# Graph diffusion through matrix powers, then edge attention with layer norms

A Trainium2 kernel in raw Bass, and a series of changes to it. Each change is traced through the code, then its result is given.

The kernel takes the 16 batch elements in four chunks of four; `chunks` runs the body for chunk 0, loops over chunks 1 to 3, and ends with a tail. A body computes the diffusion of its own chunk and, from chunk 1 on, also the attention and layer norms of the chunk before. Sync loads x and stores the output, GpSimd splits x into a high and a low part, TensorE multiplies in three passes over such pairs, the scalar engine copies high parts out of PSUM, and VectorE forms low parts and does the statistics. The eight PSUM banks are `left` (two), `yps` (four) and `att` (two). Every hand-over between engines is ordered by a hand-written semaphore whose count grows over the whole run.

## The inputs

The reference program's inputs, by name, type and shape:

~~~text
x: float32 [16, 512, 128]
adj: float32 [512, 512]
L0_gnn_alpha_train: float32 [512]
L0_gnn_w: float32 [128, 128]
L0_gnn_d: float32 [128]
L0_gnn_fc_in_w: float32 [128, 128]
L0_gnn_fc_in_b: float32 [128]
L1_gnn_W_lin: float32 [128, 128]
L1_gnn_W_val: float32 [128, 128]
L1_gnn_a: float32 [4, 32]
L1_gnn_W_out: float32 [128, 128]
L1_gnn_src: int32 [256]
L1_gnn_dst: int32 [256]
~~~

## The kernel

This version passes the check below. Parts that the changes do not touch are left out, as marked.

~~~python
from contextlib import ExitStack
from math import comb
import concourse.bass as bass
from concourse import mybir
F32 = mybir.dt.float32
F32R = mybir.dt.float32r
I32 = mybir.dt.int32
U32 = mybir.dt.uint32
ALU = mybir.AluOpType
ACT = mybir.ActivationFunctionType
P = 128
STEPS = 8
DT = 1.0 / STEPS
LN_EPS = 1e-5
LOG_EPS = 1e-8
LRELU = 0.2
LOWEST = -3.0e38
BABY = 3
def graph_kernel(nc, x, adj, alpha, w, d, fc_w, fc_b, W_lin, W_val, a, W_out, src, dst, out):
    B, N, D = x.shape
    H, DH = a.shape
    E = src.shape[0]
    NT = N // P
    ET = E // P
    CB = 512 // D
    CHUNKS = B // CB
    W = CB * D
    BH = CB * H
    K = STEPS + 1
    assert D == P and H * DH == D and N == 512 and W == 512 and 2 * E == 512 and K == BABY * BABY
    S_JOB, OUT_JOB, LEFT_JOBS = 2 * CB, 2 * CB + NT, 2 * CB + 2 * NT
    PAIRS = NT // 2
    R_JOBS = CB * PAIRS
    SM = 8
# ... lines 35 to 38 left out
    with ctx:
        def sb(name, shape, dt=F32):
            return ctx.enter_context(nc.sbuf_tensor(name, shape, dt))
        def sem(name):
            return ctx.enter_context(nc.semaphore(name))
# ... lines 44 to 116 left out
        def urow(s):
            return urows[:, s, :]
        def r_k(k):
            return rf[:, k % BABY, k // BABY, :]
        left = [ctx.enter_context(nc.psum_tensor(f"left{i}", [P, 512], F32)) for i in range(2)]
        yps = ctx.enter_context(nc.psum_tensor("yps", [P, 4, 512], F32))
        att = [ctx.enter_context(nc.psum_tensor(f"att{i}", [P, 512], F32)) for i in range(2)]
# ... lines 124 to 127 left out
        dve_step = sem("dve_step")
        exp_alpha = sem("exp_alpha")
        keys_ranked = sem("keys_ranked")
        rows_sorted, rows_copied = sem("rows_sorted"), sem("rows_copied")
        idx_ready, adj_picked, logs = sem("idx_ready"), sem("adj_picked"), sem("logs")
        log_rep_ready, log_row_ready = sem("log_rep_ready"), sem("log_row_ready")
        w_turned, w_hi, wt_ready = sem("w_turned"), sem("w_hi"), sem("wt_ready")
        q_product, q_copied = sem("q_product"), sem("q_copied")
        m_ready, m_copied, r_done, r_hi, r_lo = sem("m_ready"), sem("m_copied"), sem("r_done"), sem("r_hi"), sem("r_lo")
        ones_ready = sem("ones_ready")
        half_ready, pn_scaled = sem("half_ready"), sem("pn_scaled")
        pn_ready, pn_hi, pn_lo = sem("pn_ready"), sem("pn_hi"), sem("pn_lo")
        pow_ready, pow_hi, pow_lo = sem("pow_ready"), sem("pow_hi"), sem("pow_lo")
        u_staged, u_ready, u_rows, u_turned = sem("u_staged"), sem("u_ready"), sem("u_rows"), sem("u_turned")
        u01_turned, u01_rows, c_turned = sem("u01_turned"), sem("u01_rows"), sem("c_turned")
        bias_ready = sem("bias_ready")
        x_loaded = sem("x_loaded")
        x_free = sem("x_free")
        x_slot, x_hi, x_lo = sem("x_slot"), sem("x_hi"), sem("x_lo")
        left_ready, left_free = sem("left_ready"), sem("left_free")
        left_hi = sem("left_hi")
        xt_ready, xt_hi, xt_free = sem("xt_ready"), sem("xt_hi"), sem("xt_free")
        y_ready, y_copied, y_free = sem("y_ready"), sem("y_copied"), sem("y_free")
        s_hi, s_lo = sem("s_hi"), sem("s_lo")
        ln_stats = [sem("ln1_stats"), sem("ln2_stats")]
        ln_halves = [sem("ln1_halves"), sem("ln2_halves")]
        ln_mean = [sem("ln1_mean"), sem("ln2_mean")]
        ln_var = [sem("ln1_var"), sem("ln2_var")]
# ... lines 156 to 169 left out
        def need(eng, s, value):
            if not isinstance(value, int) or value > 0:
                eng.wait_ge(s, value)
        def xt_bank(b):
            return att[(0, 1, 1, 1)[b]]
        def passes(h1, l1, h2, l2):
            return ((h1, h2), (h1, l2), (l1, h2))
        def chunks(eng, body, tail):
            body(0, False)
            with eng.Fori(1, CHUNKS) as c:
                body(c, True)
            tail(CHUNKS - 1)
        block = ctx.enter_context(nc.Block())
        @block.sync
        def _(sp):
            def load_x(c):
                for t in range(NT):
                    sp.dma_start(xraw[:, t, :].rearrange("p (b d) -> p b d", b=CB), x_v[c, t]).then_inc(x_loaded, 16)
            def reload_x(c):
                sp.wait_ge(xt_ready, CB * c)
                sp.sem_inc(x_free, 1)
                sp.wait_ge(x_lo, CB * c)
                sp.sem_inc(x_free, 1)
                load_x(c)
            def store(cc):
                for t in range(NT):
                    if isinstance(cc, int) and cc * NT + t == CHUNKS * NT - 1:
                        sp.wait_ge(ln_last[1], 1)
                    else:
                        sp.wait_ge(ln_done[1], NT * cc + t + 1)
                    sp.dma_start(out_v[cc, t], r2[:, t, :].rearrange("p (b d) -> p b d", b=CB)).then_inc(stored, 16)
                sp.wait_ge(stored, 16 * NT * (cc + 1))
                sp.sem_inc(tv_free, 1)
            for t in range(NT):
                sp.dma_start(pn[:, t, :], adj_v[t]).then_inc(adj_loaded, 16)
            load_x(0)
            for s, e in enumerate((src, dst)):
                sp.dma_start(rows_i[:, s * E:(s + 1) * E], e.rearrange("(o e) -> o e", o=1).broadcast_to([P, E])).then_inc(edges_loaded, 16)
                sp.dma_start(cols_i[:, 2 * s:2 * s + 2], e.rearrange("(t p) -> p t", p=P),
                             allow_slow_non_contiguous=True).then_inc(edges_loaded, 16)
            for i, m in enumerate((W_lin, W_val, W_out)):
                sp.dma_start(nat[:, 2 + i, :], m).then_inc(att_loaded, 16)
# ... lines 212 to 219 left out
        def _(pool):
            pool.memset(ident[:, :], 0.0).then_inc(const_step, 1)
            pool.wait_ge(const_step, 1)
            pool.affine_select(out=ident[:, :], in_=ident[:, :], compare_op=ALU.not_equal, fill=1.0,
                               base=0, pattern=[[-1, P]], channel_multiplier=1).then_inc(ident_ready, 1)
            pool.memset(headrow[:, :, :], 1.0).then_inc(const_step, 1)
            pool.iota(iota_row, pattern=[[1, N]], base=0, channel_multiplier=0,
                      allow_small_or_imprecise_dtypes=True).then_inc(consts, 1)
            pool.iota(iota_c, pattern=[[P, NT]], base=0, channel_multiplier=1,
                      allow_small_or_imprecise_dtypes=True).then_inc(consts, 1)
            pool.wait_ge(const_step, 2)
            heads = headrow[:, :, :].rearrange("q b (h e) -> q b h e", h=H)
            pool.affine_select(out=heads, in_=heads, compare_op=ALU.is_equal, fill=0.0,
                               base=0, pattern=[[-H, CB], [-1, H], [0, DH]], channel_multiplier=1).then_inc(consts, 1)
            pool.memset(nhalf[:, :], -0.5).then_inc(consts, 1)
            def split_x(c, b):
                if b >= 2 or not isinstance(c, int):
                    pool.wait_ge(left_ready, LEFT_JOBS * c + 2 * (b - 1) if b >= 2 else LEFT_JOBS * (c - 1) + 2 * (b + 3))
                pool.sem_inc(x_slot, 1)
                pool.tensor_copy(xh[:, b % 2, :, :], xraw[:, :, b * D:(b + 1) * D]).then_inc(x_hi, 1)
                pool.wait_ge(x_hi, CB * c + b + 1)
                pool.tensor_tensor(xl[:, b % 2, :, :], xraw[:, :, b * D:(b + 1) * D],
                                   xh[:, b % 2, :, :].bitcast(F32), ALU.subtract).then_inc(x_lo, 1)
            def rsqrt(k, cc, t, n):
                ts = slice(t, t + n)
                pool.wait_ge(ln_var[k], NT * cc + t + n)
                pool.tensor_tensor(rstd[:, k, ts, :], ve[:, k, ts, :], nhalf[:, 0:n, :], ALU.pow).then_inc(ln_rstd[k], n)
                pool.wait_ge(ln_rstd[k], NT * cc + t + n)
                pool.tensor_tensor(shift[:, k, ts, :], mean[:, k, ts, :], rstd[:, k, ts, :], ALU.mult).then_inc(ln_shift[k], n)
            def body(c, attend):
                head = not attend
                pool.wait_ge(x_loaded, 16 * NT * (c + 1))
                split_x(c, 0)
                if head:
                    for t in (1, 3):
                        pool.wait_ge(pn_hi, t + 1)
                        pool.tensor_tensor(pnl[:, t, :], pn[:, t, :], pnh[:, t, :].bitcast(F32), ALU.subtract).then_inc(pn_lo, 1)
                else:
                    rsqrt(0, c - 1, 0, 2)
                split_x(c, 1)
                if attend:
                    rsqrt(0, c - 1, 2, 2)
                split_x(c, 2)
                if head:
                    pool.wait_ge(idx_ready, 1)
                    adj_flat = adj.rearrange("n (m o) -> (n m) o", o=1)
                    for t in range(ET):
                        pool.indirect_dma_start(a_edge[:, t:t + 1], None, adj_flat,
                                                bass.IndirectOffsetOnAxis(ap=idx_u[:, t:t + 1], axis=0)).then_inc(adj_picked, 16)
                split_x(c, 3)
                if attend:
                    for p in range(2):
                        pool.wait_ge(av_hi, 2 * (c - 1) + p + 1)
                        pool.tensor_tensor(avl[:, 2 * p:2 * p + 2, :], vv[:, 2 * p:2 * p + 2, :],
                                           avh[:, 2 * p:2 * p + 2, :].bitcast(F32), ALU.subtract).then_inc(av_lo, 1)
                    rsqrt(1, c - 1, 0, 2)
                    rsqrt(1, c - 1, 2, 2)
            def tail(cc):
                for t in range(NT):
                    rsqrt(0, cc, t, 1)
                rsqrt(1, cc, 0, 2)
                rsqrt(1, cc, 2, 2)
            chunks(pool, body, tail)
        @block.scalar
        def _(act):
            col = "(p o) -> p o"
            act.dma_start(alpha_c, alpha.rearrange("(t p) -> p t", p=P), allow_slow_non_contiguous=True).then_inc(alpha_loaded, 16)
            act.dma_start(nat[:, 0, :], w).then_inc(gnn_loaded, 16)
            act.dma_start(nat[:, 1, :], fc_w).then_inc(gnn_loaded, 16)
            act.dma_start(d_c, d.rearrange(col, o=1)).then_inc(gnn_loaded, 16)
            act.dma_start(b_c, fc_b.rearrange(col, o=1)).then_inc(gnn_loaded, 16)
            act.wait_ge(ones_ready, 1)
            act.activation(small[:, 93:94], ones[:, 0:1], ACT.Exp)
            act.wait_ge(alpha_loaded, 16)
            act.activation(exp_c, alpha_c, ACT.Exp, scale=-1.0).then_inc(exp_alpha, 1)
            act.wait_ge(adj_loaded, 16 * NT)
            act.wait_ge(half_ready, 1)
            for t in range(PAIRS, NT):
                act.activation(pn[:, t, :], pn[:, t, :], ACT.Copy, scale=half_c[:, t:t + 1]).then_inc(pn_scaled, 1)
            for t in range(NT):
                act.wait_ge(pn_ready, t + 1)
                act.activation(pnh[:, t, :], pn[:, t, :], ACT.Copy).then_inc(pn_hi, 1)
            act.wait_ge(q_product, 1)
            act.activation(qp[:, 1, :], att[0][:, 2 * D:3 * D], ACT.Copy, scale=DT).then_inc(q_copied, 1)
            act.wait_ge(q_product, 2)
            act.activation(qp[:, 2, :], att[0][:, 3 * D:4 * D], ACT.Copy).then_inc(q_copied, 1)
            def power_hi(n, ph):
                for t in range(NT):
                    act.wait_ge(pow_ready, NT * n + t + 1)
                    act.activation(ph[:, t, :], yps[:, t, :], ACT.Copy).then_inc(pow_hi, 1)
            def xt_copy(c, b):
                need(act, y_ready, R_JOBS * c + PAIRS * (b - 1))
                act.wait_ge(xt_ready, CB * c + b + 1)
                act.activation(kth[:, b % 2, 0, :], xt_bank(b)[:, :], ACT.Copy).then_inc(xt_hi, 1)
            def baby_hi(c, b, j):
                act.wait_ge(left_ready, LEFT_JOBS * c + 2 * b + j)
                act.activation(kth[:, b % 2, j, :], left[(j - 1) % 2][:, :], ACT.Copy).then_inc(left_hi, 1)
            def normalise(k, cc, t, tiles):
                act.wait_ge(ln_shift[k], NT * cc + t + 1)
                for b in range(CB):
                    r = tiles[:, t, b * D:(b + 1) * D]
                    ins = act.activation(r, r, ACT.Identity, bias=shift[:, k, t, b:b + 1], scale=rstd[:, k, t, b:b + 1])
                ins.then_inc(ln_done[k], 1)
            def x1_copy(cc, t, hi=x1h):
                act.wait_ge(ln_done[0], NT * cc + t + 1)
                act.activation(hi[:, t, :], x1[:, t, :], ACT.Copy).then_inc(x1_hi, 1)
            def y_copy(c, b, p):
                act.wait_ge(y_ready, R_JOBS * c + PAIRS * b + p + 1)
                ps = yps[:, 2 * p:2 * p + 2, :]
                act.activation(y2h[:, 2 * p:2 * p + 2, b * D:(b + 1) * D], ps[:, :, 2 * D:3 * D], ACT.Copy)
                act.activation(y1[:, 2 * p:2 * p + 2, b * D:(b + 1) * D], ps[:, :, D:2 * D], ACT.Copy).then_inc(y_copied, 1)
            def gather_hi(cc, b, bank, slot):
                act.wait_ge(g_ready, CB * cc + b + 1)
                act.activation(slot, bank, ACT.Copy).then_inc(g_hi, 1)
            def lin(cc, p, q_bank, v_bank):
                if p == 0:
                    act.wait_ge(tv_free, cc + 1)
                act.wait_ge(lin_ready, 4 * cc + 2 * p + 1)
                act.activation(tt[:, 2 * p:2 * p + 2, :], q_bank[:, :].rearrange("p (b e) -> p b e", b=2),
                               ACT.Copy, scale=LRELU).then_inc(q_scaled, 1)
                act.wait_ge(lin_ready, 4 * cc + 2 * p + 2)
                act.activation(vv[:, 2 * p:2 * p + 2, :], v_bank[:, :].rearrange("p (b e) -> p b e", b=2),
                               ACT.Copy).then_inc(v_copied, 1)
            def exponential(cc):
                act.wait_ge(sm_step, SM * cc + 4)
                act.activation(smf[:, :], smg[:, :], ACT.Exp).then_inc(sm_exp, 1)
            def av_copy(cc, p):
                act.wait_ge(av_ready, 2 * cc + p + 1)
                act.activation(avh[:, 2 * p:2 * p + 2, :], vv[:, 2 * p:2 * p + 2, :], ACT.Copy).then_inc(av_hi, 1)
            def u_hi(cc, t):
                act.wait_ge(u2_ready, ET * cc + t + 1)
                act.activation(uh[:, t, :], att[t][:, :], ACT.Copy).then_inc(u2_hi, 1)
            def body(c, attend):
                head = not attend
                if head:
                    power_hi(0, p1h)
                    baby_hi(c, 0, 1)
                    act.wait_ge(q_product, 3)
                    act.activation(qp[:, 3:5, :].rearrange("p i e -> p (i e)"), att[1][:, 0:2 * D], ACT.Copy).then_inc(q_copied, 1)
                    power_hi(1, p2h)
                    act.wait_ge(q_product, 4)
                    act.activation(qp[:, 5:9, :].rearrange("p i e -> p (i e)"), att[0][:, :], ACT.Copy).then_inc(q_copied, 1)
                    baby_hi(c, 0, 2)
                    power_hi(2, p3h)
# ... lines 364 to 420 left out
                for t in range(NT):
                    act.wait_ge(left_free, LEFT_JOBS * c + S_JOB + t + 1)
                    act.activation(sh[:, t, :], y1[:, t, :], ACT.Copy).then_inc(s_hi, 1)
                if attend:
                    for t in range(NT):
                        normalise(1, c - 1, t, r2)
            def tail(cc):
# ... lines 428 to 430 left out
                act.wait_ge(ln_last[0], 1)
                act.activation(y2h[:, NT - 1, :], x1[:, NT - 1, :], ACT.Copy).then_inc(x1_hi, 1)
                for b in range(CB):
                    gather_hi(cc, b, yps[:, b, :], (gh[:, b, :] if b < 2 else kth[:, 0, b - 2, :]))
# ... lines 435 to 445 left out
        def _(pe):
            def flat(ap):
                return ap.rearrange("p i e -> p (i e)")
            def accumulate(out_ap, todo):
                for i, (l, r) in enumerate(todo):
                    mm = pe.matmul(out_ap, l, r, start=(i == 0), stop=(i == len(todo) - 1))
                return mm
            pe.wait_ge(ident_ready, 1)
            pe.wait_ge(gnn_loaded, 64)
            for i in range(2):
                mm = pe.transpose(att[0][:, i * D:(i + 1) * D], nat[:, i, :], ident[:, :])
            mm.then_inc(w_turned, 1)
            pe.wait_ge(pn_ready, NT)
            for t in range(NT):
                for n in range(NT):
                    mm = pe.transpose(yps[:, t, n * P:(n + 1) * P], pn[:, n, t * P:(t + 1) * P], ident[:, :])
                mm.then_inc(pow_ready, 1)
                if t == 1:
                    pe.wait_ge(wt_ready, 1)
                    pe.matmul(att[0][:, 2 * D:3 * D], wtd, wt, start=True, stop=True).then_inc(q_product, 1)
            pe.wait_ge(q_copied, 1)
            pe.matmul(att[0][:, 3 * D:4 * D], qp[:, 1, :], qp[:, 1, :], start=True, stop=True).then_inc(q_product, 1)
            def power(n, ph, pl):
                pe.wait_ge(pow_lo, NT * (n - 1))
                for t in range(NT):
                    cols = slice(t * P, (t + 1) * P)
                    accumulate(yps[:, t, :], [q for k in range(NT) for q in passes(
                        pnh[:, k, cols], pnl[:, k, cols], ph[:, k, :], pl[:, k, :])]).then_inc(pow_ready, 1)
            def u_step(s, ph, pl):
                pe.wait_ge(u_staged, s + 1)
                accumulate(att[1][:, :], [q for m in range(NT) for q in passes(
                    us_h[:, m, 0:P], us_l[:, m, 0:P], ph[:, m, :], pl[:, m, :])]).then_inc(u_ready, 1)
            def turn(s, n):
                pe.wait_ge(u_rows, s + 1)
                for t in range(NT):
                    mm = pe.matmul(att[0][:, n * t:n * t + n], urow(s)[0:n, t * P:(t + 1) * P], ident[0:n, 0:n], start=True, stop=True)
                mm.then_inc(u_turned, 1)
            def left_bank(c, job):
                need(pe, left_free, LEFT_JOBS * c + job - 1)
                return left[job % 2]
            def turn_x(c, b):
                for t in range(NT):
                    mm = pe.transpose(xt_bank(b)[:, t * P:(t + 1) * P], xraw[:, t, b * D:(b + 1) * D], ident[:, :])
                mm.then_inc(xt_ready, 1)
            def baby(c, b, j, ph, pl):
                pe.wait_ge(x_lo, CB * c + b + 1)
                accumulate(left_bank(c, 2 * b + j - 1)[:, :], [q for m in range(NT) for q in passes(
                    xh[:, b % 2, m, :], xl[:, b % 2, m, :], ph[:, m, :], pl[:, m, :])]).then_inc(left_ready, 1)
            def rights(c, b, p):
                if p == 0:
                    pe.wait_ge(xt_free, CB * c + b + 1)
                    pe.wait_ge(left_free, LEFT_JOBS * c + 2 * (b + 1))
                need(pe, y_free, R_JOBS * c + PAIRS * b + p - 1)
                for n in (2 * p, 2 * p + 1):
                    cols = slice(n * P, (n + 1) * P)
                    mm = accumulate(yps[:, n, 0:BABY * D], [q for j in range(BABY) for q in passes(
                        kth[:, b % 2, j, cols], ktl[:, b % 2, j, cols], rh[:, j, :], rl[:, j, :])])
                mm.then_inc(y_ready, 1)
            def giant(c, job, n, zh, zl, arrived, count):
                ps = left_bank(c, job)
                cols = slice(n * P, (n + 1) * P)
                for m in range(NT):
                    if n == 0 and count(m) is not None:
                        pe.wait_ge(arrived, count(m))
                    for i, (l, r) in enumerate(passes(p3h[:, m, cols], p3l[:, m, cols], zh[:, m, :], zl[:, m, :])):
                        mm = pe.matmul(ps[:, :], l, r, start=(m == 0 and i == 0), stop=(m == NT - 1 and i == 2))
                mm.then_inc(left_ready, 1)
            def gather(cc, b):
                cols = slice(b * D, (b + 1) * D)
                accumulate(att[b % 2][:, :], [(x[:, t, cols], pick[:, t, :]) for t in range(NT) for x in (x1h, x1l)]).then_inc(g_ready, 1)
            def lin(cc, p, hi, lo, banks):
                pe.wait_ge(g_lo, CB * cc + 2 * p + 2)
                for i in range(2):
                    cols = slice(i * E, (i + 1) * E)
                    accumulate(banks[i][:, :].rearrange("p (b e) -> p b e", b=2),
                               passes(wh[:, i, :], wl[:, i, :], hi[:, 0:2, cols], lo[:, 0:2, cols])).then_inc(lin_ready, 1)
            def scores(cc, bank):
                pe.wait_ge(q_leaky, 2 * (cc + 1))
                accumulate(bank, [(apad[:, b * BH:(b + 1) * BH], tt[:, b, :]) for b in range(CB)]).then_inc(score_ready, 1)
            def attention(cc, *banks):
                pe.wait_ge(sm_step, SM * (cc + 1))
                pe.wait_ge(v_copied, 2 * (cc + 1))
                for p in range(2):
                    for b in (2 * p, 2 * p + 1):
                        mm = pe.matmul(banks[p][:, (b % 2) * E:(b % 2 + 1) * E], headrow[:, b, :], sme[:, :], start=True, stop=True)
                    mm.then_inc(head_ready, 1)
            def u_tiles(cc):
                pe.wait_ge(av_lo, 2 * (cc + 1))
                for t in range(ET):
                    es = slice(t * P, (t + 1) * P)
                    for b in range(CB):
                        mm = accumulate(att[t][:, b * D:(b + 1) * D], passes(avh[:, b, es], avl[:, b, es], wh[:, 2, :], wl[:, 2, :]))
                    mm.then_inc(u2_ready, 1)
            def z_sums(cc, n, bank):
                if n == 0:
                    pe.wait_ge(u2_lo, ET * (cc + 1))
                cols = slice(n * P, (n + 1) * P)
                accumulate(bank, [(onesrc[:, t, cols], u[:, t, :]) for t in range(ET) for u in (uh, ul)]).then_inc(z_ready, 1)
            def s_tile(c, t):
                giant(c, S_JOB + t, t, y2h, y2l, y_free, lambda m: R_JOBS * c + R_JOBS - 1 + m // 2 if m % 2 == 0 else None)
            def out_tile(c, t):
                giant(c, OUT_JOB + t, t, sh, sl, s_lo, lambda m: NT * c + m + 1)
            def body(c, attend):
                head = not attend
                if attend:
                    out_tile(c - 1, 0)
                    pe.wait_ge(x_loaded, 16 * NT * (c + 1))
                    pe.wait_ge(z_sum, NT * (c - 1) + 3)
                    turn_x(c, 0)
                if attend:
                    out_tile(c - 1, 1)
                    out_tile(c - 1, 2)
                    out_tile(c - 1, 3)
                if head:
                    pe.wait_ge(pow_lo, NT)
                    baby(c, 0, 1, p1h, p1l)
                    pe.wait_ge(q_copied, 2)
                    pe.matmul(att[1][:, 0:2 * D], qp[:, 2, :], flat(qp[:, 1:3, :]), start=True, stop=True).then_inc(q_product, 1)
                    pe.wait_ge(pn_lo, NT)
                    power(2, p1h, p1l)
                    pe.wait_ge(q_copied, 3)
                    pe.matmul(att[0][:, :], qp[:, 4, :], flat(qp[:, 1:5, :]), start=True, stop=True).then_inc(q_product, 1)
                    pe.wait_ge(pow_lo, 2 * NT)
                    baby(c, 0, 2, p2h, p2l)
                    pe.wait_ge(q_copied, 4)
                    pe.matmul(att[1][:, :], nat[:, 1, :], flat(qp[:, 1:5, :]), start=True, stop=True)
                    mm = pe.matmul(att[0][:, :], nat[:, 1, :], flat(qp[:, 5:9, :]), start=True, stop=True)
                    mm.then_inc(m_ready, 1)
                    power(3, p2h, p2l)
                    pe.wait_ge(m_copied, 1)
                    turn_x(c, 0)
                    turn_x(c, 1)
                else:
                    pe.wait_ge(z_sum, NT * c)
                    turn_x(c, 1)
                    baby(c, 0, 1, p1h, p1l)
                    baby(c, 0, 2, p2h, p2l)
                baby(c, 1, 1, p1h, p1l)
                baby(c, 1, 2, p2h, p2l)
                if head:
                    pe.wait_ge(xt_free, 1)
                    pe.wait_ge(att_loaded, 64)
                    for i in range(3):
# ... lines 589 to 596 left out
                    mm.then_inc(w_turned, 1)
                    pe.wait_ge(xt_free, 2)
                    for s in range(2):
                        mm = accumulate(att[1][:, s * E:(s + 1) * E], [(rep[:, s, t, :], perm[:, t, :]) for t in range(ET)])
                    mm.then_inc(rows_sorted, 1)
                    pe.wait_ge(r_lo, 1)
                    pe.wait_ge(pow_lo, 3 * NT)
                if attend:
                    pe.wait_ge(xt_free, CB * c + 2)
                    pe.wait_ge(x1_lo, NT * c)
                    gather(c - 1, 0)
# ... lines 608 to 623 left out
                if attend:
                    gather(c - 1, 2)
                    pe.wait_ge(xt_free, CB * c + 3)
                    gather(c - 1, 3)
                baby(c, 2, 2, p2h, p2l)
                if attend:
                    lin(c - 1, 1, gh, gl, att)
                if head:
                    pe.wait_ge(xt_free, 3)
                    u_step(0, p1h, p1l)
                    for i in range(BABY):
# ... lines 635 to 707 left out
                    z_sums(cc, n, yps[:, n, :])
            chunks(pe, body, tail)
        @block.vector
        def _(dve):
            done = [0]
            def link(ins):
                done[0] += 1
                ins.then_inc(dve_step, 1)
                dve.wait_ge(dve_step, done[0])
            dve.memset(ones[:, :], 1.0).then_inc(ones_ready, 1)
            dve.memset(us_h[:, :, :].rearrange("p t c -> p (t c)").bitcast(F32), 0.0)
            dve.memset(us_l[:, :, :].rearrange("p t c -> p (t c)").bitcast(F32), 0.0)
            dve.memset(apad[:, :], 0.0)
            dve.memset(seg[:, :], LOWEST)
            dve.memset(same[:, :], 0.0)
            dve.memset(u01[:, :, 0:1], 1.0)
            dve.memset(log_eps, LOG_EPS).then_inc(consts, 1)
            dve.wait_ge(exp_alpha, 1)
            link(dve.tensor_scalar(exp_c, exp_c, 1.0, None, ALU.add))
            link(dve.reciprocal(half_c, exp_c))
            link(dve.tensor_scalar(half_c, half_c, DT / 2, None, ALU.mult))
            dve.sem_inc(half_ready, 1)
            link(dve.tensor_scalar(diag_c, half_c, -1.0, 1.0 - DT, ALU.mult, ALU.add))
            dve.wait_ge(adj_loaded, 16 * NT)
            for t in range(PAIRS):
                ins = dve.tensor_scalar(pn[:, t, :], pn[:, t, :], half_c[:, t:t + 1], None, ALU.mult)
            link(ins)
            dve.wait_ge(ident_ready, 1)
            for t in range(NT):
                if t >= PAIRS:
                    dve.wait_ge(pn_scaled, t - PAIRS + 1)
                dg = pn[:, t, t * P:(t + 1) * P]
                dve.scalar_tensor_tensor(out=dg, in0=ident[:, :], scalar=diag_c[:, t:t + 1], in1=dg,
                                         op0=ALU.mult, op1=ALU.add).then_inc(pn_ready, 1)
            dve.wait_ge(gnn_loaded, 64)
            dve.wait_ge(w_turned, 1)
            dve.tensor_scalar(d_c, d_c, 0.0, 1.0, ALU.max, ALU.min)
            link(dve.tensor_copy(wt, att[0][:, 0:D]))
            dve.tensor_scalar(wtd, wt, d_c, None, ALU.mult)
            dve.tensor_copy(r_k(STEPS), att[0][:, D:2 * D]).then_inc(wt_ready, 1)
            dve.tensor_copy(qp[:, 0, :], ident[:, :])
            def power_lo(n, ph, pl):
                for t in range(NT):
                    dve.wait_ge(pow_hi, NT * n + t + 1)
                    dve.tensor_tensor(pl[:, t, :], yps[:, t, :], ph[:, t, :].bitcast(F32), ALU.subtract).then_inc(pow_lo, 1)
            def rank_edges():
                dve.wait_ge(edges_loaded, 64)
                dve.wait_ge(consts, 5)
                dve.tensor_copy(rows_f, rows_i)
                link(dve.tensor_copy(cols_f, cols_i))
# ... lines 758 to 766 left out
                for t in range(ET):
                    ins = dve.tensor_scalar(perm[:, t, :], iota_row[:, 0:E], rank_c[:, t:t + 1], None, ALU.is_equal)
                ins.then_inc(keys_ranked, 1)
            def edge_index():
                dve.wait_ge(w_hi, 1)
# ... lines 772 to 799 left out
            def make_r():
# ... lines 801 to 811 left out
                dve.sem_inc(r_done, 1)
            def stage(col, n, ps):
                link(dve.tensor_copy(us_h[:, :, col:col + n], ps))
                link(dve.tensor_tensor(us_l[:, :, col:col + n], ps, us_h[:, :, col:col + n].bitcast(F32), ALU.subtract))
                dve.sem_inc(u_staged, 1)
            def u_copy(s, n):
                dve.wait_ge(u_ready, s + 1)
                link(dve.tensor_copy(urow(s)[0:n, :], att[1][0:n, :]))
                dve.sem_inc(u_rows, 1)
            def xt_lo(c, b):
                dve.wait_ge(xt_hi, CB * c + b + 1)
                dve.tensor_tensor(ktl[:, b % 2, 0, :], xt_bank(b)[:, :], kth[:, b % 2, 0, :].bitcast(F32), ALU.subtract).then_inc(xt_free, 1)
            def baby_lo(c, b, j):
                dve.wait_ge(left_hi, 2 * CB * c + 2 * b + j)
                dve.tensor_tensor(ktl[:, b % 2, j, :], left[(j - 1) % 2][:, :], kth[:, b % 2, j, :].bitcast(F32),
                                  ALU.subtract).then_inc(left_free, 1)
            def y_split(c, b, p, with_bias):
                dve.wait_ge(y_copied, R_JOBS * c + PAIRS * b + p + 1)
                ps = yps[:, 2 * p:2 * p + 2, :]
                rows, cols = slice(2 * p, 2 * p + 2), slice(b * D, (b + 1) * D)
                dve.tensor_tensor(y2l[:, rows, cols], ps[:, :, 2 * D:3 * D], y2h[:, rows, cols].bitcast(F32), ALU.subtract)
                if with_bias:
                    dve.tensor_tensor(y0[:, rows, cols], ps[:, :, 0:D], bias[:, rows, :], ALU.add).then_inc(y_free, 1)
                else:
                    dve.tensor_copy(y0[:, rows, cols], ps[:, :, 0:D]).then_inc(y_free, 1)
            def s_add(c, t):
                job = S_JOB + t
                dve.wait_ge(left_ready, LEFT_JOBS * c + job + 1)
                dve.tensor_tensor(y1[:, t, :], left[job % 2][:, :], y1[:, t, :], ALU.add).then_inc(left_free, 1)
            def s_split(c, t):
                dve.wait_ge(s_hi, NT * c + t + 1)
                dve.tensor_tensor(sl[:, t, :], y1[:, t, :], sh[:, t, :].bitcast(F32), ALU.subtract).then_inc(s_lo, 1)
            def gather_lo(cc, b, bank, hi, lo):
                dve.wait_ge(g_hi, CB * cc + b + 1)
                dve.tensor_tensor(lo, bank, hi.bitcast(F32), ALU.subtract).then_inc(g_lo, 1)
            def leaky(cc, p, bank):
                dve.wait_ge(q_scaled, 2 * cc + p + 1)
                dve.tensor_tensor(tt[:, 2 * p:2 * p + 2, :], bank[:, :].rearrange("p (b e) -> p b e", b=2),
                                  tt[:, 2 * p:2 * p + 2, :], ALU.max).then_inc(q_leaky, 1)
            def attend_values(cc, p, bank):
                dve.wait_ge(head_ready, 2 * cc + p + 1)
                v = vv[:, 2 * p:2 * p + 2, :].rearrange("p b e -> p (b e)")
                dve.tensor_tensor(v, bank, v, ALU.mult).then_inc(av_ready, 1)
            def u_lo(cc, t):
                dve.wait_ge(u2_hi, ET * cc + t + 1)
                dve.tensor_tensor(ul[:, t, :], att[t][:, :], uh[:, t, :].bitcast(F32), ALU.subtract).then_inc(u2_lo, 1)
            def out_add(cc, t):
                job = OUT_JOB + t
                dve.wait_ge(left_ready, LEFT_JOBS * cc + job + 1)
                dve.tensor_tensor(x1[:, t, :], left[job % 2][:, :], y0[:, t, :], ALU.add).then_inc(left_free, 1)
                dve.wait_ge(left_free, LEFT_JOBS * cc + job + 1)
            def z_add(cc, t, bank):
                dve.wait_ge(z_ready, NT * cc + t + 1)
                dve.tensor_tensor(r2[:, t, :], bank, x1[:, t, :], ALU.add).then_inc(z_sum, 1)
                dve.wait_ge(z_sum, NT * (cc + 1) + t + 1)
            def stats(k, cc, t, rows):
                for b in range(CB):
                    ins = dve.bn_stats(st[:, k, t, b, :], rows[:, b * D:(b + 1) * D])
                ins.then_inc(ln_stats[k], 1)
            def moments(k, cc, t, n):
                ts = slice(t, t + n)
                dve.wait_ge(ln_stats[k], NT * cc + t + n)
                dve.tensor_tensor(mean[:, k, ts, :], st[:, k, ts, :, 1], st[:, k, ts, :, 4], ALU.add)
                dve.tensor_tensor(both[:, k, ts, :], st[:, k, ts, :, 2], st[:, k, ts, :, 5], ALU.add)
                dve.tensor_tensor(apart[:, k, ts, :], st[:, k, ts, :, 1], st[:, k, ts, :, 4], ALU.subtract).then_inc(ln_halves[k], n)
                dve.wait_ge(ln_halves[k], NT * cc + t + n)
                dve.scalar_tensor_tensor(out=apart[:, k, ts, :], in0=apart[:, k, ts, :], scalar=0.25, in1=apart[:, k, ts, :],
                                         op0=ALU.mult, op1=ALU.mult)
                dve.tensor_scalar(ve[:, k, ts, :], both[:, k, ts, :], 1.0 / D, LN_EPS, ALU.mult, ALU.add)
                dve.tensor_scalar(mean[:, k, ts, :], mean[:, k, ts, :], -0.5, None, ALU.mult).then_inc(ln_mean[k], n)
                dve.wait_ge(ln_mean[k], NT * cc + t + n)
                dve.tensor_tensor(ve[:, k, ts, :], ve[:, k, ts, :], apart[:, k, ts, :], ALU.add).then_inc(ln_var[k], n)
            def normalise_last(k, cc, tiles):
                dve.wait_ge(ln_rstd[k], NT * (cc + 1))
                for b in range(CB):
                    r = tiles[:, NT - 1, b * D:(b + 1) * D]
                    ins = dve.tensor_scalar(r, r, mean[:, k, NT - 1, b:b + 1], rstd[:, k, NT - 1, b:b + 1], ALU.add, ALU.mult)
                ins.then_inc(ln_last[k], 1)
            def x1_split(cc, t, hi=x1h, lo=x1l):
                dve.wait_ge(x1_hi, NT * cc + t + 1)
                dve.tensor_tensor(lo[:, t, :], x1[:, t, :], hi[:, t, :].bitcast(F32), ALU.subtract).then_inc(x1_lo, 1)
            def sm(cc, n, ins):
                ins.then_inc(sm_step, 1)
                dve.wait_ge(sm_step, SM * cc + n)
            def softmax_max(cc, bank):
                dve.wait_ge(score_ready, cc + 1)
                sm(cc, 1, dve.tensor_tensor(sme[:, :], bank, logrow[:, :], ALU.add))
                sm(cc, 2, dve.tensor_tensor_scan(smf[:, :], seg[:, 0:E], sme[:, :], LOWEST, ALU.add, ALU.max))
                sm(cc, 3, dve.tensor_tensor_scan(smg[:, ::-1], seg[:, E:0:-1], smf[:, ::-1], LOWEST, ALU.add, ALU.max))
                dve.tensor_tensor(smg[:, :], sme[:, :], smg[:, :], ALU.subtract).then_inc(sm_step, 1)
            def softmax_sum(cc):
                dve.wait_ge(sm_exp, cc + 1)
                sm(cc, 5, dve.tensor_tensor_scan(smg[:, :], same[:, :], smf[:, :], 0.0, ALU.mult, ALU.add))
                sm(cc, 6, dve.tensor_tensor_scan(sme[:, ::-1], seg[:, E:0:-1], smg[:, ::-1], LOWEST, ALU.add, ALU.max))
                sm(cc, 7, dve.reciprocal(smg[:, :], sme[:, :]))
                dve.tensor_tensor(sme[:, :], smf[:, :], smg[:, :], ALU.mult).then_inc(sm_step, 1)
            def body(c, attend):
                head = not attend
# ... lines 910 to 913 left out
                    stats(0, c - 1, 1, x1[:, 1, :])
                    moments(0, c - 1, 0, 2)
                    out_add(c - 1, 2)
                    stats(0, c - 1, 2, x1[:, 2, :])
                    out_add(c - 1, 3)
                    stats(0, c - 1, 3, x1[:, 3, :])
                    moments(0, c - 1, 2, 2)
                if head:
                    power_lo(0, p1h, p1l)
                    for t in (0, 2):
                        dve.wait_ge(pn_hi, t + 1)
                        dve.tensor_tensor(pnl[:, t, :], pn[:, t, :], pnh[:, t, :].bitcast(F32), ALU.subtract).then_inc(pn_lo, 1)
                    baby_lo(c, 0, 1)
                    for t in range(NT):
                        ins = dve.tensor_reduce(u01[:, t, 1:2], pn[:, t, :], mybir.AxisListType.X, ALU.add)
                    link(ins)
                    dve.tensor_copy(us_h[:, :, 0:1], u01[:, :, 1:2])
                    rank_edges()
                    dve.tensor_tensor(us_l[:, :, 0:1], u01[:, :, 1:2], us_h[:, :, 0:1].bitcast(F32), ALU.subtract).then_inc(u_staged, 1)
                    power_lo(1, p2h, p2l)
                    baby_lo(c, 0, 2)
# ... lines 935 to 937 left out
                    dve.tensor_tensor(rl[:, :, :].rearrange("p j e -> p (j e)"), rf[:, :, :, :].rearrange("p j i e -> p (j i e)"),
                                      rh[:, :, :].rearrange("p j e -> p (j e)").bitcast(F32), ALU.subtract).then_inc(r_lo, 1)
                if attend:
                    x1_split(c - 1, 0)
# ... lines 942 to 1085 left out
_INS = ['x', 'adj', 'L0_gnn_alpha_train', 'L0_gnn_w', 'L0_gnn_d', 'L0_gnn_fc_in_w', 'L0_gnn_fc_in_b', 'L1_gnn_W_lin',
        'L1_gnn_W_val', 'L1_gnn_a', 'L1_gnn_W_out', 'L1_gnn_src', 'L1_gnn_dst']
_OUTS = [((16, 512, 128), 'float32')]
def kernel(**inputs):
# ... lines 1090 to 1095 left out
    for name in _INS:
        a = _np.ascontiguousarray(inputs[name])
        arrays[f"in_{name}_dram"] = a
        args.append(nc.dram_tensor(f"in_{name}_dram", a.shape, _mybir.dt.from_np(a.dtype), kind="ExternalInput").ap())
    for i, (shape, dtype) in enumerate(_OUTS):
        dt = _mybir.dt.from_np(_np.dtype(dtype))
        args.append(nc.dram_tensor(f"out_{i}_dram", shape, dt, kind="ExternalOutput").ap())
# ... lines 1103 to 1107 left out
~~~

## The check

Each version is built for the chip and then run in the instruction-level simulator with its race detector on. The run must end, and the outputs must be finite and agree with the reference within bounds. A version can fail by a data race (a PSUM bank conflict among them), a semaphore race, a deadlock, NaN or inf, wrong values, a read of memory that it has not written, or a refusal by the build. The simulator fills memory that was never written with NaN and refuses most reads of bytes that still belong to an earlier tile.

## Change 1, to the kernel above

~~~diff
--- before.py
+++ after.py
@@ -551,7 +551,10 @@
                     out_tile(c - 1, 0)
                     pe.wait_ge(x_loaded, 16 * NT * (c + 1))
                     pe.wait_ge(z_sum, NT * (c - 1) + 3)
-                    turn_x(c, 0)
+                else:
+                    pe.wait_ge(x_loaded, 16 * NT)
+                    pe.wait_ge(q_copied, 2)
+                turn_x(c, 0)
                 if attend:
                     out_tile(c - 1, 1)
                     out_tile(c - 1, 2)
@@ -559,21 +562,19 @@
                 if head:
                     pe.wait_ge(pow_lo, NT)
                     baby(c, 0, 1, p1h, p1l)
-                    pe.wait_ge(q_copied, 2)
-                    pe.matmul(att[1][:, 0:2 * D], qp[:, 2, :], flat(qp[:, 1:3, :]), start=True, stop=True).then_inc(q_product, 1)
+                    pe.wait_ge(q_copied, 3)
+                    pe.wait_ge(xt_free, 1)
+                    pe.matmul(att[0][:, :], qp[:, 4, :], flat(qp[:, 1:5, :]), start=True, stop=True).then_inc(q_product, 1)
                     pe.wait_ge(pn_lo, NT)
                     power(2, p1h, p1l)
-                    pe.wait_ge(q_copied, 3)
-                    pe.matmul(att[0][:, :], qp[:, 4, :], flat(qp[:, 1:5, :]), start=True, stop=True).then_inc(q_product, 1)
-                    pe.wait_ge(pow_lo, 2 * NT)
-                    baby(c, 0, 2, p2h, p2l)
                     pe.wait_ge(q_copied, 4)
                     pe.matmul(att[1][:, :], nat[:, 1, :], flat(qp[:, 1:5, :]), start=True, stop=True)
                     mm = pe.matmul(att[0][:, :], nat[:, 1, :], flat(qp[:, 5:9, :]), start=True, stop=True)
                     mm.then_inc(m_ready, 1)
+                    pe.wait_ge(pow_lo, 2 * NT)
+                    baby(c, 0, 2, p2h, p2l)
                     power(3, p2h, p2l)
                     pe.wait_ge(m_copied, 1)
-                    turn_x(c, 0)
                     turn_x(c, 1)
                 else:
                     pe.wait_ge(z_sum, NT * c)
~~~

The first chunk's turn_x(c, 0) moves ahead of the first baby, the later products move with new waits, and the matmul of qp[:, 2, :] into att[1] leaves this body. Two things are to be checked: whether q_product still reaches each count the scalar engine needs before TensorE's wait for q_copied at 3, and whether xt_free reaches 1 without work TensorE issues after its wait.

The scalar engine follows q_product: after its waits for 1 and 2 it has raised q_copied to 2, and its next copy of a product stands behind `act.wait_ge(q_product, 3)`. TensorE raises q_product once at `t == 1` and once with the matmul of qp[:, 1, :], so the count is 2 when its body starts. There the next matmul that raises it is that of qp[:, 4, :], behind `pe.wait_ge(q_copied, 3)`. The third copy waits for the third product, and TensorE issues the third product only after the third copy. Both counts stay at 2, and the run cannot end.

The next line, `pe.wait_ge(xt_free, 1)`, closes a second circle. xt_lo raises xt_free after xt_hi, which xt_copy raises. The scalar engine's first body runs from power_hi(0, p1h) to power_hi(2, p3h) without an xt_copy, and power_hi(1, p2h) waits for pow_ready at 5. The transposes give 4; the fifth comes from power(2, p1h, p1l), behind the xt_free wait. The q_copied wait stands one line earlier, so its circle is met first.

Verdict: it deadlocks.

Result: the version deadlocked.

~~~text
DeadlockException: Deadlock detected!
simulate(): machine quiescent with 29 timeline(s) still parked — deadlock:
  core 0 I-198: parked on SemWait { wait: SyncWait { sync_type: semaphore, id: 150, ant_name: Some("left_ready"), wait_mode: sem_ge_imm, wait_value: Some(2), wait_reg: None }, receive_overhead_ns: 8 }
  core 0 I-2155: parked on SemWait { wait: SyncWait { sync_type: semaphore, id: 135, ant_name: Some("pow_hi"), wait_mode: sem_ge_imm, wait_value: Some(5), wait_reg: None }, receive_overhead_ns: 7 }
  core 0 I-2157: parked on DeviceAcquire { device: Engine { engine: DVE, component: WAIT_STAGE }, role: OTHER, parts: DeviceParts { mask: 65535, mode: 0 } }
  core 0 I-2159: parked on DeviceAcquire { device: Engine { engine: DVE, component: WAIT_STAGE }, role: OTHER, parts: DeviceParts { mask: 65535, mode: 0 } }
[cut]
~~~

## Change 2, to the kernel above

~~~diff
--- before.py
+++ after.py
@@ -235,8 +235,7 @@
             def split_x(c, b):
                 if b >= 2 or not isinstance(c, int):
                     pool.wait_ge(left_ready, LEFT_JOBS * c + 2 * (b - 1) if b >= 2 else LEFT_JOBS * (c - 1) + 2 * (b + 3))
-                pool.sem_inc(x_slot, 1)
-                pool.tensor_copy(xh[:, b % 2, :, :], xraw[:, :, b * D:(b + 1) * D]).then_inc(x_hi, 1)
+                pool.tensor_scalar(xh[:, b % 2, :, :], xraw[:, :, b * D:(b + 1) * D], 1.0, None, ALU.mult).then_inc(x_hi, 1)
                 pool.wait_ge(x_hi, CB * c + b + 1)
                 pool.tensor_tensor(xl[:, b % 2, :, :], xraw[:, :, b * D:(b + 1) * D],
                                    xh[:, b % 2, :, :].bitcast(F32), ALU.subtract).then_inc(x_lo, 1)
~~~

In split_x the increment of x_slot is removed, and the copy of xraw into xh becomes a tensor_scalar multiply by 1.0. Two things are to be checked: whether no engine waits on x_slot anywhere in the kernel, and whether the tensor_scalar leaves in xh the same rounded values as tensor_copy, under the same x_loaded and left_ready waits.

`pool.sem_inc(x_slot, 1)` stood in front of the copy, so its count told no engine that xh had been written, and no printed line waits on it. The users of these buffers take their order from other counts. GpSimd's subtraction follows `pool.wait_ge(x_hi, CB * c + b + 1)`, TensorE's baby follows `pe.wait_ge(x_lo, CB * c + b + 1)`, and Sync's reload_x waits for xt_ready and x_lo at CB * c. x_hi and x_lo still rise by one per split, so the hand-over of xh, xl and xraw stands on counts that the diff keeps.

An fp32 value times 1.0 is that value, so tensor_scalar hands the write into xh the number that tensor_copy handed it, and the type of xh rounds it alike. xl is xraw minus the stored xh, so the pair stands for xraw as before. The instruction keeps its place behind x_loaded at 16 * NT * (c + 1), which is 64 for the first chunk. For b = 2 it also stays behind left_ready at 16c + 2, when both baby products on slot 0 are done. The same values reach the same slots in the same order.

Verdict: it passes the check.

Result: the version passed the check.

## Change 3, to the kernel above

This one passes the check and is taken as given; later changes start from it.

~~~diff
--- before.py
+++ after.py
@@ -235,7 +235,6 @@
             def split_x(c, b):
                 if b >= 2 or not isinstance(c, int):
                     pool.wait_ge(left_ready, LEFT_JOBS * c + 2 * (b - 1) if b >= 2 else LEFT_JOBS * (c - 1) + 2 * (b + 3))
-                pool.sem_inc(x_slot, 1)
                 pool.tensor_copy(xh[:, b % 2, :, :], xraw[:, :, b * D:(b + 1) * D]).then_inc(x_hi, 1)
                 pool.wait_ge(x_hi, CB * c + b + 1)
                 pool.tensor_tensor(xl[:, b % 2, :, :], xraw[:, :, b * D:(b + 1) * D],
~~~

## Change 4, on top of change 3

~~~diff
--- before.py
+++ after.py
@@ -134,7 +134,6 @@
         w_turned, w_hi, wt_ready = sem("w_turned"), sem("w_hi"), sem("wt_ready")
         q_product, q_copied = sem("q_product"), sem("q_copied")
         m_ready, m_copied, r_done, r_hi, r_lo = sem("m_ready"), sem("m_copied"), sem("r_done"), sem("r_hi"), sem("r_lo")
-        ones_ready = sem("ones_ready")
         half_ready, pn_scaled = sem("half_ready"), sem("pn_scaled")
         pn_ready, pn_hi, pn_lo = sem("pn_ready"), sem("pn_hi"), sem("pn_lo")
         pow_ready, pow_hi, pow_lo = sem("pow_ready"), sem("pow_hi"), sem("pow_lo")
@@ -143,7 +142,7 @@
         bias_ready = sem("bias_ready")
         x_loaded = sem("x_loaded")
         x_free = sem("x_free")
-        x_slot, x_hi, x_lo = sem("x_slot"), sem("x_hi"), sem("x_lo")
+        x_hi, x_lo = sem("x_hi"), sem("x_lo")
         left_ready, left_free = sem("left_ready"), sem("left_free")
         left_hi = sem("left_hi")
         xt_ready, xt_hi, xt_free = sem("xt_ready"), sem("xt_hi"), sem("xt_free")
@@ -287,8 +286,7 @@
             act.dma_start(nat[:, 1, :], fc_w).then_inc(gnn_loaded, 16)
             act.dma_start(d_c, d.rearrange(col, o=1)).then_inc(gnn_loaded, 16)
             act.dma_start(b_c, fc_b.rearrange(col, o=1)).then_inc(gnn_loaded, 16)
-            act.wait_ge(ones_ready, 1)
-            act.activation(small[:, 93:94], ones[:, 0:1], ACT.Exp)
+            act.activation(small[:, 93:94], small[:, 93:94], ACT.Exp)
             act.wait_ge(alpha_loaded, 16)
             act.activation(exp_c, alpha_c, ACT.Exp, scale=-1.0).then_inc(exp_alpha, 1)
             act.wait_ge(adj_loaded, 16 * NT)
@@ -713,7 +711,7 @@
                 done[0] += 1
                 ins.then_inc(dve_step, 1)
                 dve.wait_ge(dve_step, done[0])
-            dve.memset(ones[:, :], 1.0).then_inc(ones_ready, 1)
+            dve.memset(ones[:, :], 1.0)
             dve.memset(us_h[:, :, :].rearrange("p t c -> p (t c)").bitcast(F32), 0.0)
             dve.memset(us_l[:, :, :].rearrange("p t c -> p (t c)").bitcast(F32), 0.0)
             dve.memset(apad[:, :], 0.0)
~~~

The semaphores ones_ready and x_slot are deleted, and the early Exp activation reads small[:, 93:94], its own output, instead of ones. Two things are to be checked: whether small[:, 93:94] has been written before that activation reads it, and whether every remaining reader of ones is ordered after its memset without ones_ready.

Ahead of the activation the scalar engine issues five loads, into alpha_c, nat[:, 0, :], nat[:, 1, :], d_c and b_c, and waits for none of them there. With `act.wait_ge(ones_ready, 1)` gone, the first wait in its stream is `act.wait_ge(alpha_loaded, 16)`, which stands after the activation. So no write by a load or by another engine is ordered ahead of it. The write that the line itself makes into small[:, 93:94] is its output, and its input is the same column, which has to be read before that output exists. The column holds memory that was never written, and the check refuses the read.

The wait on ones_ready ordered the read of ones[:, 0:1] in this activation. That operand goes together with the wait, and the memset of ones remains VectorE's first instruction, so that read needs no order any more. The activation changes only column 93; the fault is against the check's rule on unwritten memory.

Verdict: it reads memory that it has not written, or goes out of bounds.

Result: the version read memory that it had not written, or went out of bounds.

~~~text
RuntimeError: Attempt to read data for sbuf tensor small (id: 53) accessed memory that's uninitialized
~~~
